# A change to a kernel

A Trainium2 kernel in Tile. Each change is traced through the code before it is run; then its result is given, and at the end why.

## The inputs

From the reference program:

~~~python
kernel_name = 'mk_prb_d1_jaxref_r4_0970cb'
_drawn_inputs = setup_inputs
def setup_inputs(seed: int=0):
    np.random.seed(seed)
    _w = jnp.asarray
    def _L0_attn_setup():
        import jax, jax.numpy as jnp
        import numpy as np
        B, L, D = (2, 512, 256)
        H, HD = (16, 64)
        LD = 64
        key = jax.random.key(seed)
        ks = jax.random.split(key, 6)
        s = lambda fan_in: 1.0 / np.sqrt(fan_in)
        x_bld = jax.random.normal(ks[0], (B, L, D), dtype=jnp.float32)
        Wq = jax.random.normal(ks[1], (D, H, HD), dtype=jnp.float32) * s(D)
        Wkv_down = jax.random.normal(ks[2], (D, LD), dtype=jnp.float32) * s(D)
        Wk_up = jax.random.normal(ks[3], (LD, H, HD), dtype=jnp.float32) * s(LD)
        Wv_up = jax.random.normal(ks[4], (LD, H, HD), dtype=jnp.float32) * s(LD)
        Wout = jax.random.normal(ks[5], (H, HD, D), dtype=jnp.float32) * s(H * HD)
        return {'x_bld': x_bld, 'Wq': Wq, 'Wkv_down': Wkv_down, 'Wk_up': Wk_up, 'Wv_up': Wv_up, 'Wout': Wout}
    _L0_attn_in = _L0_attn_setup()
    def _L0_ffn_setup():
        import jax, jax.numpy as jnp
        import numpy as np
        D_MODEL = 256
        key = jax.random.key(seed)
        k_x, k_w, k_a1, k_a2 = jax.random.split(key, 4)
        x = jax.random.normal(k_x, (4, 512, D_MODEL), dtype=jnp.float32)
        weight = jax.random.normal(k_w, (D_MODEL, D_MODEL), dtype=jnp.float32) * 0.02
        aux_weight1 = jax.random.normal(k_a1, (D_MODEL, D_MODEL), dtype=jnp.float32) * 0.02
        aux_weight2 = jax.random.normal(k_a2, (D_MODEL, D_MODEL), dtype=jnp.float32) * 0.02
        bias = jnp.zeros((D_MODEL,), dtype=jnp.float32)
        return {'x': x, 'weight': weight, 'aux_weight1': aux_weight1, 'aux_weight2': aux_weight2, 'bias': bias}
    _L0_ffn_in = _L0_ffn_setup()
    _d = {'L0_attn_x_bld': _L0_attn_in['x_bld'], 'L0_attn_Wq': _L0_attn_in['Wq'], 'L0_attn_Wkv_down': _L0_attn_in['Wkv_down'], 'L0_attn_Wk_up': _L0_attn_in['Wk_up'], 'L0_attn_Wv_up': _L0_attn_in['Wv_up'], 'L0_attn_Wout': _L0_attn_in['Wout'], 'L0_ffn_weight': _L0_ffn_in['weight'], 'L0_ffn_aux_weight1': _L0_ffn_in['aux_weight1'], 'L0_ffn_aux_weight2': _L0_ffn_in['aux_weight2'], 'L0_ffn_bias': _L0_ffn_in['bias']}
    _x0 = _d['L0_attn_x_bld']
    _d['L0_attn_x_bld'] = jax.random.normal(jax.random.fold_in(jax.random.key(seed), 1), (8, 1024, 256), dtype=_x0.dtype)
    del _x0
    return _d
def setup_inputs(seed=0):
    import zlib
    import numpy as np
    out = dict(_drawn_inputs(seed))
    spreads = {'L0_ffn_bias': (0.0, 0.1)}
    factors = {}
    for name, (base, spread) in spreads.items():
        noise = np.random.default_rng([zlib.crc32(name.encode()), seed]).standard_normal(out[name].shape)
        drawn = base * np.exp(spread * noise) if base else spread * noise
        out[name] = jnp.asarray(drawn.astype(out[name].dtype))
    for name, factor in factors.items():
        out[name] = (out[name] * factor).astype(out[name].dtype)
    return out
~~~

## The kernel

This version passes the check below.

~~~python
import math
from contextlib import ExitStack, nullcontext
import concourse.bass as bass
import concourse.tile as tile
from concourse import mybir
from concourse.masks import make_identity
from concourse._compat import with_exitstack
F32 = mybir.dt.float32
FR = mybir.dt.float32r
F16 = mybir.dt.float16
BF = mybir.dt.bfloat16
I32 = mybir.dt.int32
AF = mybir.ActivationFunctionType
ALU = mybir.AluOpType
AX = mybir.AxisListType
PSUM = bass.MemoryType.PSUM
EPS = 1e-5
POOL_LO = 0.95
HI_DVE = 256
MAN = []
XPB = 2
AB = 2
SB = 2
PB = 4
HB = 4
TB = 4
YB = 2
QB = 2
NM = 4
YN = 4
YTB = 2
MOVE = "sync"
TU = (7.5, 14.5)
AHEAD_Q = 40.0
LAG = 4
POST_BY = 0.6
REST_BY = 3.0
PREP_FROM = 0.05
PREP_BY = 0.45
XSC = 256.0
VSC = 64.0
@with_exitstack
def kernel_body(
    ctx: ExitStack,
    tc: tile.TileContext,
    x: bass.AP,
    wq: bass.AP,
    wdown: bass.AP,
    wkup: bass.AP,
    wvup: bass.AP,
    wout: bass.AP,
    fw: bass.AP,
    fa1: bass.AP,
    fa2: bass.AP,
    fbias: bass.AP,
    out: bass.AP,
):
    nc = tc.nc
    B, L, D = x.shape
    H = wq.shape[1]
    NP = H // 2
    NQ, NY = min(NM, NP), min(YN, NP)
    NG = NP // NY
    NB = L // 128
    NT = L // 512
    assert D == 256 and wq.shape[2] == 64 and wdown.shape[1] == 64
    const = ctx.enter_context(tc.tile_pool(name="const", bufs=1))
    ident = const.tile([128, 128], F32, name="ident")
    make_identity(nc, ident)
    mask = const.tile([128, 1024], BF, name="mask")
    nc.gpsimd.memset(mask, 0.0)
    nc.gpsimd.affine_select(
        out=mask[:, 896:1024],
        in_=mask[:, 896:1024],
        pattern=[[-1, 128]],
        compare_op=ALU.is_ge,
        fill=-3.0e38,
        base=0,
        channel_multiplier=1,
    )
    GH = const.tile([128, 2, NP, 128], F16, name="GH")
    GL = const.tile([128, 2, NP, 128], F16, name="GL")
    VOH = const.tile([128, NP, 256], F16, name="VOH")
    VOL = const.tile([128, NP, 256], F16, name="VOL")
    WDH = const.tile([128, 2, 128], F16, name="WDH")
    WDL = const.tile([128, 2, 128], F16, name="WDL")
    W3H = const.tile([128, 2, 256], F16, name="W3H")
    W3L = const.tile([128, 2, 256], F16, name="W3L")
    BI = const.tile([2, 256], FR, name="BI")
    ON2 = const.tile([2, 128], FR, name="ON2")
    nc.gpsimd.memset(ON2.bitcast(F32), 1.0)
    IT = const.tile([128, 1], F32, name="IT")
    IS = const.tile([128, 1], F32, name="IS")
    T8 = const.tile([128, 1], F32, name="T8")
    OM = const.tile([128, 1], F32, name="OM")
    TS = const.tile([128, 1], F32, name="TS")
    def split(hi, lo, src, scale):
        nc.scalar.activation(hi, src, AF.Identity, scale=scale)
        nc.vector.scalar_tensor_tensor(lo, src, scale, hi, ALU.mult, ALU.subtract)
    ones16 = const.tile([16, 128], F32, name="ones16")
    nc.gpsimd.memset(ones16, 1.0)
    def col(name, n=1, dt=F32):
        return const.tile([128, n], dt, name=name)
    def mag(dst, src):
        nc.vector.tensor_reduce(dst, src, AX.X, ALU.max, apply_absolute_value=True)
    def powers(m, n, name):
        t = col(f"{name}t", n)
        nc.vector.tensor_scalar(t, m, 2.0 ** -40, 2.0 ** 40, ALU.max, ALU.min)
        e = col(f"{name}e", n, I32)
        nc.vector.tensor_scalar(e, t.bitcast(I32), 0x7F800000, None, ALU.bitwise_and)
        iv = col(f"{name}i", n)
        nc.vector.tensor_scalar(iv.bitcast(I32), e, -1, 254 << 23, ALU.mult, ALU.add)
        return e.bitcast(F32), e, iv
    def times(dst, a_, b_, c_):
        nc.vector.tensor_scalar(dst, a_, b_, c_, ALU.mult, ALU.mult)
    def blocks_of_two(bd, pk):
        nc.scalar.copy(bd[0:64, 0:64], pk[0:64, :])
        nc.vector.tensor_copy(bd[64:128, 64:128], pk[64:128, :])
        return bd
    xp = ctx.enter_context(tc.tile_pool(name="xp", bufs=2))
    sp = ctx.enter_context(tc.tile_pool(name="sp", bufs=4))
    ps_x = ctx.enter_context(tc.tile_pool(name="ps_x", bufs=XPB, space=PSUM))
    xb, xn_s, CKH, CKL, VV, XN, QX, Y = {}, {}, {}, {}, {}, {}, {}, {}
    def load(b):
        t = xp.tile([128, NB, 256], F32, tag="x", name="xb")
        xb[b] = t
        nh = NB // 2
        for h in range(2):
            nc.sync.dma_start(
                t[:, h * nh : (h + 1) * nh, :],
                x[b, h * nh * 128 : (h + 1) * nh * 128, :].rearrange(
                    "(n p) d -> p n d", p=128
                ),
            )
    def stats(b, i0, n):
        t = xb[b]
        st = sp.tile([128, NB, 6], F32, tag="bst", name="st", bufs=2)
        mv = sp.tile([128, NB, 2], F32, tag="mv", name="mv", bufs=3)
        for i in range(n):
            nc.vector.bn_stats(st[:, i, :], t[:, i0 + i, :])
            yield
        for i in range(n):
            nc.vector.bn_aggr(mv[:, i, :], st[:, i, :])
        yield
        tl = lambda name: sp.tile([128, NB], F32, tag=name, name=name, bufs=3)[:, 0:n]
        v, r, w = tl("v"), tl("r"), tl("w")
        for i in range(n):
            xn_s[b, i0 + i] = (mv[:, i, 0:1], r[:, i : i + 1])
        nc.vector.tensor_scalar(v, mv[:, 0:n, 1], EPS, None, ALU.add)
        yield
        nc.vector.tensor_scalar(
            r.bitcast(I32), v.bitcast(I32), 1, None, ALU.arith_shift_right
        )
        yield
        nc.vector.tensor_scalar(
            r.bitcast(I32), r.bitcast(I32), -1, 0x5F3759DF, ALU.mult, ALU.add
        )
        nc.vector.tensor_scalar(v, v, -0.5, None, ALU.mult)
        yield
        for _ in range(3):
            nc.vector.tensor_tensor(w, r, r, ALU.mult)
            yield
            nc.vector.tensor_tensor(w, w, v, ALU.mult)
            yield
            nc.vector.scalar_tensor_tensor(r, w, 1.5, r, ALU.add, ALU.mult)
            yield
        nc.vector.tensor_scalar(r, r, XSC, None, ALU.mult)
        yield
    NSTAT = 4 + NB + 1 + 3 + 10
    def prep_x(b, T):
        xn = sp.tile([128, 4, 256], F32, tag="xn", name="xn", bufs=1)
        for k in range(4):
            i = T * 4 + k
            nc.vector.tensor_scalar(
                xn[:, k, :],
                xb[b][:, i, :],
                *xn_s[b, i],
                ALU.subtract,
                ALU.mult,
            )
            yield
        xhl = sp.tile([128, 2, 4, 256], F16, tag="xhl", name="xhl", bufs=1)
        XN[b, T] = xp.tile([128, 2, 4, 2, 128], F16, tag="xN", name="xN")
        nc.scalar.copy(xhl[:, 0, :, :], xn)
        yield
        nc.vector.tensor_tensor(xhl[:, 1, :, :], xn, xhl[:, 0, :, :], ALU.subtract)
        nc.sync.dma_start(
            XN[b, T].rearrange("p s k a t -> p (s k a) t"),
            xhl.rearrange("p s k d -> p (s k d)"),
            transpose=True,
        )
        yield
    with tc.tile_pool(name="wst", bufs=1) as ws, tc.tile_pool(
        name="wrot", bufs=3
    ) as wr, tc.tile_pool(name="wps", bufs=8 - XPB, space=PSUM) as wp:
        wd = ws.tile([128, 2, 2, 64], F32, name="wd")
        wqs = ws.tile([128, 2, H * 64], F32, name="wqs")
        wks = ws.tile([128, H * 64], F32, name="wks")
        for r in range(2):
            nc.scalar.dma_start(wd[:, :, r, :], wdown.rearrange("(a p) c -> p a c", p=128))
        for a in range(2):
            nc.scalar.dma_start(
                wqs[:, a, :], wq[a * 128 : (a + 1) * 128].rearrange("p h k -> p (h k)")
            )
        xb[0] = xp.tile([128, NB, 256], F32, tag="x", name="xb")
        nh = NB // 2
        load_half = lambda h: nc.sync.dma_start(
            xb[0][:, h * nh : (h + 1) * nh, :],
            x[0, h * nh * 128 : (h + 1) * nh * 128, :].rearrange("(n p) d -> p n d", p=128),
        )
        load_half(0)
        for r in range(2):
            nc.sync.dma_start(
                wks[r * 64 : r * 64 + 64, :], wkup.rearrange("c h k -> c (h k)")
            )
        load_half(1)
        for _ in stats(0, 0, nh):
            pass
        for _ in prep_x(0, 0):
            pass
        def over_partitions(m, n, name, pool=wp, tag="wp"):
            p1 = pool.tile([16, 128], F32, tag=tag, name=f"{name}p1")
            nc.tensor.transpose(p1[0:n, :], m, ident)
            m1 = const.tile([16, 1], F32, name=f"{name}m1")
            nc.vector.tensor_reduce(m1[0:n, :], p1[0:n, :], AX.X, ALU.max)
            dg = const.tile([16, 16], F32, name=f"{name}dg")
            nc.vector.tensor_scalar(dg[0:n, 0:n], ident[0:n, 0:n], m1[0:n, :], None, ALU.mult)
            p2 = pool.tile([128, 16], F32, tag=tag, name=f"{name}p2")
            nc.tensor.matmul(p2[:, 0:n], ones16[0:n, :], dg[0:n, 0:n], start=True, stop=True)
            return p2[:, 0:n]
        bdk = [ws.tile([128, 128], F32, name=f"bdk{i}") for i in range(4)]
        for t in bdk:
            nc.gpsimd.memset(t, 0.0)
        def stage(p):
            cs = slice(p * 128, (p + 1) * 128)
            pq = wp.tile([128, 256], F32, tag="wp", name="pq")
            for a in range(2):
                nc.tensor.transpose(pq[:, a * 128 : (a + 1) * 128], wqs[:, a, cs], ident)
            wqt = wr.tile([128, 256], F32, name="wqt")
            nc.scalar.copy(wqt, pq)
            pk = wp.tile([128, 64], F32, tag="wp", name="pk")
            nc.tensor.transpose(pk, wks[0:64, cs], ident[:64, :64])
            return wqt, blocks_of_two(bdk[p % 4], pk)
        def product(p, wqt, bk):
            pg = wp.tile([128, 2, 128], F32, tag="wp", name="pg")
            for a in range(2):
                nc.tensor.matmul(
                    pg[:, a, :], wqt[:, a * 128 : (a + 1) * 128], bk, start=True, stop=True
                )
            return pg
        pt = wp.tile([128, 256], F32, tag="wp", name="pt")
        for a in range(2):
            nc.tensor.transpose(
                pt[:, a * 128 : (a + 1) * 128],
                wd[:, a, :, :].rearrange("p r c -> p (r c)"),
                ident,
            )
        m3 = col("m3", 3)
        mag(m3[:, 0:1], pt)
        mq2 = col("mq2", 2)
        for a in range(2):
            mag(mq2[:, a : a + 1], wqs[:, a, :])
        mag(m3[:, 1:2], wks)
        nc.vector.tensor_reduce(m3[:, 2:3], mq2, AX.X, ALU.max)
        g3 = over_partitions(m3, 3, "g3")
        staged = [stage(0)]
        sc, ec, ic = powers(m3[:, 0:2], 2, "pc")
        sG, eG, iG = powers(g3, 3, "pg")
        wds, gs = col("wds"), col("gs")
        times(gs, iG[:, 1:2], iG[:, 2:3], 2.0 ** 7)
        nc.vector.tensor_scalar(wds, iG[:, 0:1], 2.0 ** 13, None, ALU.mult)
        split(WDH, WDL, wd.rearrange("p a r c -> p a (r c)"), wds)
        di = col("di", 1, I32)
        nc.vector.tensor_tensor(di, ec[:, 0:1], ec[:, 1:2], ALU.subtract)
        nc.vector.tensor_scalar(di, di, 127 << 23, None, ALU.add)
        nc.vector.tensor_tensor(di, di, eG[:, 2:3], ALU.subtract)
        nc.vector.tensor_scalar(di, di, 1, None, ALU.arith_shift_right)
        nc.vector.tensor_scalar(di, di, -(1 << 23), None, ALU.bitwise_and)
        tau, itau = col("tau"), col("itau")
        nc.vector.tensor_scalar(tau.bitcast(I32), di, 127 << 23, None, ALU.add)
        nc.vector.tensor_scalar(itau.bitcast(I32), di, -1, 127 << 23, ALU.mult, ALU.add)
        times(IT, sG[:, 0:1], itau, 2.0 ** -13 / XSC)
        times(IS, sG[:, 0:1], ic[:, 0:1], 2.0 ** -13 / XSC * VSC)
        times(T8, sG[:, 1:2], sG[:, 2:3], 2.0 ** -7 / XSC / 8.0)
        nc.vector.tensor_scalar(T8, T8, tau, None, ALU.mult)
        for p in range(NP):
            if p + 1 < NP:
                staged.append(stage(p + 1))
            split(GH[:, :, p, :], GL[:, :, p, :], product(p, *staged[p]), gs)
    hp = ctx.enter_context(tc.tile_pool(name="hp", bufs=2))
    pp = ctx.enter_context(tc.tile_pool(name="pp", bufs=4))
    ps_s = ctx.enter_context(tc.tile_pool(name="ps_s", bufs=SB, space=PSUM))
    ps_a = ctx.enter_context(tc.tile_pool(name="ps_a", bufs=AB, space=PSUM))
    wrest = ctx.enter_context(tc.tile_pool(name="wrest", bufs=1))
    fws = wrest.tile([128, 2, 256], F32, name="fws")
    a1s = wrest.tile([128, 2, 256], F32, name="a1s")
    a2s = wrest.tile([128, 2, 256], F32, name="a2s")
    bs = wrest.tile([1, 256], F32, name="bs")
    bdv = [wrest.tile([128, 128], F32, name=f"bdv{i}") for i in range(2)]
    for t in bdv:
        nc.gpsimd.memset(t, 0.0)
    wst = xp.tile([128, NB, 256], F32, tag="x", name="wst")
    wvs = wst[0:64, 0 : H // 4, :].rearrange("p a c -> p (a c)")
    wtt, t1 = wst[:, 4:6, :], wst[:, 6:8, :]
    wos = hp.tile([128, NP, 256], F32, tag="y", name="wos", bufs=YB)
    nc.sync.dma_start(wvs, wvup.rearrange("c h k -> c (h k)"))
    nc.sync.dma_start(wos, wout.rearrange("(p h) k o -> (h k) p o", h=2))
    nc.scalar.dma_start(fws, fw.rearrange("(a p) d -> p a d", p=128))
    nc.scalar.dma_start(a1s, fa1.rearrange("(a p) d -> p a d", p=128))
    nc.scalar.dma_start(a2s, fa2.rearrange("(a p) d -> p a d", p=128))
    nc.sync.dma_start(bs, fbias.rearrange("(a d) -> a d", a=1))
    def px(shape, name):
        return ps_x.tile(shape, F32, tag="px", name=name)
    def weights():
        nc.vector.tensor_scalar(wvs, wvs, sc[0:64, 0:1], 1.0 / VSC, ALU.mult, ALU.mult)
        yield
        m2 = col("m2", 2)
        nc.gpsimd.memset(m2, 0.0)
        mag(m2[0:64, 0:1], wvs)
        yield
        mw = col("mw", 2)
        for g in range(2):
            mag(mw[:, g : g + 1], wos[:, g * NP // 2 : (g + 1) * NP // 2, :].rearrange("p a o -> p (a o)"))
            yield
        nc.vector.tensor_reduce(m2[:, 1:2], mw, AX.X, ALU.max)
        sV, eV, iV = powers(over_partitions(m2, 2, "g2", ps_x, "px"), 2, "pv")
        vos = col("vos")
        times(vos, iV[:, 0:1], iV[:, 1:2], 2.0 ** 7)
        times(OM, sV[:, 0:1], sV[:, 1:2], 2.0 ** -7)
        yield
        for p in range(NP):
            pk = px([128, 64], "pk")
            nc.tensor.transpose(pk, wvs[:, p * 128 : (p + 1) * 128], ident[:64, :64])
            bd = blocks_of_two(bdv[p % 2], pk)
            yield
            pv = px([128, 256], "pv")
            nc.tensor.matmul(pv, bd, wos[:, p, :], start=True, stop=True)
            split(VOH[:, p, :], VOL[:, p, :], pv, vos)
            yield
        for a in range(2):
            pw = px([128, 256], "pw")
            for c in range(2):
                nc.tensor.transpose(
                    pw[:, c * 128 : (c + 1) * 128], fws[:, c, a * 128 : (a + 1) * 128], ident
                )
            nc.scalar.copy(wtt[:, a, :], pw)
        yield
        for lhs, rhs, dst, name in ((a1s, wtt, t1, "p1"), (t1, a2s, wtt, "p3")):
            for e in range(2):
                ps = px([128, 256], name)
                for a in range(2):
                    nc.tensor.matmul(
                        ps,
                        lhs[:, a, e * 128 : (e + 1) * 128],
                        rhs[:, a, :],
                        start=(a == 0),
                        stop=(a == 1),
                    )
                nc.scalar.copy(dst[:, e, :], ps)
            yield
        m1 = col("m1")
        mag(m1, wtt.rearrange("p a f -> p (a f)"))
        yield
        sW, eW, iW = powers(over_partitions(m1, 1, "g1", ps_x, "px"), 1, "pw")
        w3s = col("w3s")
        nc.vector.tensor_scalar(w3s, iW, 2.0 ** 13, None, ALU.mult)
        nc.vector.tensor_scalar(TS, sW, 2.0 ** -13 / XSC, None, ALU.mult)
        split(W3H, W3L, wtt, w3s)
        yield
        times(bs, bs, iW[0:1, :], 2.0 ** 13 * XSC)
        bhl = const.tile([1, 2, 256], FR, name="bhl")
        nc.scalar.copy(bhl[:, 0, :], bs)
        nc.vector.tensor_tensor(bhl[:, 1, :], bs, bhl[:, 0, :].bitcast(F32), ALU.subtract)
        for r in range(2):
            nc.sync.dma_start(BI[r : r + 1, :].bitcast(F32), bhl[:, r, :].bitcast(F32))
        yield
        for ii in range(4):
            ffn(0, 0, ii)
            yield
    NREST = 5 + 2 * NP + 1 + 2 + 1 + 1 + 1 + 4
    def prep_c(b, T):
        if T == 0:
            CKH[b] = xp.tile([128, L], F16, tag="ckh", name="ckh")
            CKL[b] = xp.tile([64, L], F16, tag="ckl", name="ckl")
            VV[b] = xp.tile([128, NB, 130], F16, tag="vv", name="vv")
            nc.gpsimd.memset(VV[b], 1.0)
        ckh, ckl, vv = CKH[b], CKL[b], VV[b]
        xH, xL = XN[b, T][:, 0, :, :, :], XN[b, T][:, 1, :, :, :]
        cs = slice(T * 512, (T + 1) * 512)
        ps = ps_x.tile([128, 4, 128], F32, tag="px", name="psc")
        n = 0
        for w_, x_ in ((WDH, xH), (WDH, xL), (WDL, xH)):
            for a in range(2):
                nc.tensor.matmul(
                    ps, w_[:, a, :], x_[:, :, a, :], start=(n == 0), stop=(n == 5)
                )
                n += 1
        pf = ps.rearrange("p k t -> p (k t)")
        nc.scalar.activation(ckh[:, cs], pf, AF.Identity, scale=IT)
        nc.vector.scalar_tensor_tensor(
            ckl[:, cs], pf[0:64, :], IT[0:64, :], ckh[0:64, cs], ALU.mult, ALU.subtract
        )
        yield
        vt = sp.tile([128, 512], F16, tag="vt", name="vt", bufs=1)
        nc.scalar.activation(vt, pf, AF.Identity, scale=IS)
        nc.vector.scalar_tensor_tensor(
            vt[64:128, :], pf[64:128, :], IS[64:128, :], vt[64:128, :], ALU.mult, ALU.subtract
        )
        v2 = sp.tile([128, 4, 2, 64], F16, tag="v2", name="v2", bufs=1)
        nc.sync.dma_start(v2.rearrange("p j t c -> p j (t c)"), vt, transpose=True)
        yield
        yield
        nc.vector.tensor_copy(
            vv[:, T * 4 : T * 4 + 4, :].rearrange("p j (t c) -> p j t c", c=65)[:, :, :, 0:64],
            v2,
        )
    def ffn(b, T, ii):
        xH, xL = XN[b, T][:, 0, :, :, :], XN[b, T][:, 1, :, :, :]
        ps = ps_x.tile([128, 256], F32, tag="px", name="psf")
        n = 0
        for x_, w_ in ((xH, W3H), (xL, W3H), (xH, W3L)):
            for a in range(2):
                nc.tensor.matmul(
                    ps, x_[:, ii, a, :], w_[:, a, :], start=(n == 0), stop=False
                )
                n += 1
        nc.tensor.matmul(ps, ON2, BI, start=False, stop=True)
        th = sp.tile([128, 256], F32, tag="th", name="th", bufs=2)
        nc.scalar.activation(th, ps, AF.Tanh, scale=TS)
        xs = xb[b][:, T * 4 + ii, :]
        nc.gpsimd.tensor_tensor(xs, xs, th, ALU.add)
    def proj_q(b, T, p):
        xH, xL = XN[b, T][:, 0, :, :, :], XN[b, T][:, 1, :, :, :]
        g = p // NQ
        if p % NQ == 0:
            QX[b, T, g] = [
                hp.tile([128, NQ, 512], F16, tag=f"q{i}", name=f"q{i}", bufs=QB)
                for i in range(3)
            ]
        q0, q1, qt = QX[b, T, g]
        ps = ps_x.tile([128, 4, 128], F32, tag="px", name="psq")
        n = 0
        for w_, x_ in ((GH, xH), (GH, xL), (GL, xH)):
            for a in range(2):
                nc.tensor.matmul(
                    ps, w_[:, a, p, :], x_[:, :, a, :], start=(n == 0), stop=(n == 5)
                )
                n += 1
        split(q0[:, p % NQ, :], qt[:, p % NQ, :], ps.rearrange("p k t -> p (k t)"), T8)
        if p % NQ == NQ - 1:
            getattr(nc, MOVE).dma_start(q1[0:64, :, :], q0[64:128, :, :])
            getattr(nc, MOVE).dma_start(q1[64:128, :, :], qt[64:128, :, :])
            getattr(nc, MOVE).dma_start(q0[64:128, :, :], qt[0:64, :, :])
        yield
    GROUPS = (
        [(((0, 0), (1, 128), (2, 384), (3, 768)), ((3, 2), (1, 0)))],
        [
            (((4, 0), (7, 640)), ((4,), (7,))),
            (((5, 0), (6, 768)), ((5,), (6,))),
        ],
    )
    class Group:
        pass
    def scores(unit, h, gi):
        b, T, p = unit
        q = QX[b, T, p // NQ][h]
        pieces, tiles = GROUPS[T][gi]
        off = dict(pieces)
        k = Group()
        k.unit, k.h, k.pieces = unit, h, pieces
        k.width = sum((i + 1) * 128 for i, _ in pieces)
        k.P = pp.tile([128, 1664], F32, tag="P", name="P", bufs=PB)
        for ti, tl in enumerate(tiles):
            ps = ps_s.tile([128, 1024], F32, tag="ps", name="pss")
            nm = sp.tile([128, 2], F32, tag="nm", name="nm", bufs=8)
            for a, i in enumerate(tl):
                n = (i + 1) * 128
                qs = slice((i % 4) * 128, (i % 4 + 1) * 128)
                v = ps[:, a * 512 : a * 512 + n]
                for c in range(0, n, 512):
                    e = min(c + 512, n)
                    nc.tensor.matmul(
                        v[:, c:e], q[:, p % NQ, qs], CKH[b][:, c:e], start=True, stop=False
                    )
                    nc.tensor.matmul(
                        v[:, c:e], q[0:64, p % NQ, qs], CKL[b][:, c:e], start=False, stop=True
                    )
            for a, i in enumerate(tl):
                n = (i + 1) * 128
                v = ps[:, a * 512 : a * 512 + n]
                nc.vector.tensor_tensor_reduce(
                    out=k.P[:, off[i] : off[i] + n],
                    in0=v,
                    in1=mask[:, 1024 - n : 1024],
                    scale=-1.0,
                    scalar=3.0e38,
                    op0=ALU.add,
                    op1=ALU.min,
                    accum_out=nm[:, a : a + 1],
                )
                P = k.P[:, off[i] : off[i] + n]
                nc.scalar.activation(P, P, AF.Exp, bias=nm[:, a : a + 1], scale=-1.0)
            yield ti, len(tiles)
        W = k.width
        hl = pp.tile([128, 2, 1664], F16, tag="hl", name="hl", bufs=HB)
        k.t = pp.tile([128, 26, 128], F16, tag="hlt", name="hlt", bufs=TB)
        flat = hl.rearrange("p a c -> p (a c)")
        hi, lo = flat[:, 0:W], flat[:, W : 2 * W]
        wh = W - HI_DVE
        nc.scalar.copy(hi[:, :wh], k.P[:, :wh])
        if HI_DVE:
            nc.vector.tensor_copy(hi[:, wh:], k.P[:, wh:W])
        wp_ = int(W * POOL_LO) // 64 * 64
        nc.gpsimd.tensor_tensor(lo[:, :wp_], k.P[:, :wp_], hi[:, :wp_], ALU.subtract)
        if wp_ < W:
            nc.vector.tensor_tensor(lo[:, wp_:], k.P[:, wp_:W], hi[:, wp_:], ALU.subtract)
        nb = W // 128
        nc.sync.dma_start(k.t[:, : 2 * nb, :], flat[:, : 2 * W], transpose=True)
        k.nb = nb
        fifo.append(k)
    accs = {}
    fifo = []
    todo = []
    def weighted(k, i, o):
        b, T, p = k.unit
        vv = VV[b]
        key = (k.unit, k.h)
        if key not in accs:
            accs[key] = [ps_a.tile([128, 4, 66], F32, tag="acc", name="acc"), 0]
        rec = accs[key]
        acc = rec[0]
        ii = i % 4
        for j in range(i + 1):
            hi = k.t[:, o // 128 + j, :]
            lo = k.t[:, k.nb + o // 128 + j, :]
            f = rec[1] == 0
            rec[1] += 1
            l = rec[1] == 16 * T + 10
            nc.tensor.matmul(acc[:, ii, 0:65], hi, vv[:, j, 0:65], start=f, stop=False)
            nc.tensor.matmul(acc[:, ii, 0:64], hi, vv[:, j, 65:129], start=False, stop=False)
            nc.tensor.matmul(acc[:, ii, 0:65], lo, vv[:, j, 0:65], start=False, stop=l)
        if l:
            g = p // NY
            if (b, T, g) not in Y:
                Y[b, T, g] = hp.tile([128, 4, 2 * NY, 64], F32, tag="y", name="y", bufs=YB)
            rl = sp.tile([128, 4], F32, tag="rl", name="rl", bufs=2)
            nc.vector.reciprocal(rl, acc[:, :, 64])
            nc.vector.tensor_tensor(
                Y[b, T, g][:, :, 2 * (p % NY) + k.h, :],
                acc[:, :, 0:64],
                rl.unsqueeze(2).to_broadcast([128, 4, 64]),
                ALU.mult,
            )
            del accs[key]
            done[b, T, g] = done.get((b, T, g), 0) + 1
    def halve(b, T, g, ii, yt):
        yf = Y[b, T, g][:, ii, :, :].rearrange("p h c -> p (h c)")
        ps = ps_x.tile([128, NY, 128], F32, tag="px", name="psy")
        for k in range(NY):
            nc.tensor.transpose(ps[:, k, :], yf[:, k * 128 : (k + 1) * 128], ident)
        nc.scalar.copy(yt[:, 0, :, :], ps)
        nc.vector.tensor_tensor(yt[:, 1, :, :], ps, yt[:, 0, :, :], ALU.subtract)
    def posts(k):
        hidx, g = divmod(k, NG)
        b, T = halves[hidx]
        yts = []
        for step in range(5):
            if step < 4:
                yts.append(hp.tile([128, 2, NY, 128], F16, tag="yt", name="yt", bufs=YTB))
                halve(b, T, g, step, yts[-1])
                yield
            if step == 0:
                continue
            y0, i = yts[step - 1], T * 4 + step - 1
            po = ps_x.tile([128, 256], F32, tag="px", name="pso")
            n = 0
            for p in range(NY):
                for a, w_ in ((0, VOH), (0, VOL), (1, VOH)):
                    nc.tensor.matmul(
                        po,
                        y0[:, a, p, :],
                        w_[:, g * NY + p, :],
                        start=(n == 0),
                        stop=(n == 3 * NY - 1),
                    )
                    n += 1
            xs = xb[b][:, i, :]
            nc.vector.scalar_tensor_tensor(xs, po, OM, xs, ALU.mult, ALU.add)
            if hidx == len(halves) - 1 and g == NG - 1:
                nc.sync.dma_start(out[b, i * 128 : (i + 1) * 128, :], xs)
            yield
        if hidx < len(halves) - 1 and g == NG - 1:
            nc.sync.dma_start(
                out[b, T * 512 : (T + 1) * 512, :].rearrange("(k p) d -> p k d", p=128),
                xb[b][:, T * 4 : T * 4 + 4, :],
            )
    units = [(b, T, p) for b in range(B) for T in range(NT) for p in range(NP)]
    halves = [(b, T) for b in range(B) for T in range(NT)]
    NU = len(units)
    done = {}
    def prep(hidx):
        b, T = halves[hidx]
        if T == 0 and b:
            load(b)
            for _ in range(4):
                yield
            yield from stats(b, 0, NB)
        if hidx == 1:
            yield from stats(0, NB // 2, NB // 2)
        if hidx:
            yield from prep_x(b, T)
        yield from prep_c(b, T)
        yield
        if hidx:
            srest.to(1.0)
        for ii in range(4 if hidx else 0):
            ffn(b, T, ii)
            yield
    tu = [0.0]
    for b_, T_, p_ in units:
        tu.append(tu[-1] + TU[T_])
    class Stream:
        def __init__(self, make, at, cost, need=None):
            self.make, self.at, self.cost, self.need = make, at, cost, need
            self.u, self.k, self.g, self.total = 0, 0, None, len(at) - 1
        def pos(self):
            u = self.u
            if u == self.total:
                return self.at[u]
            return self.at[u] + (self.at[u + 1] - self.at[u]) * min(0.999, self.k / self.cost(u))
        def to(self, target):
            while self.u < self.total and self.pos() < target - 1e-6:
                if self.g is None:
                    if self.need:
                        self.need(self.u)
                    self.g = self.make(self.u)
                try:
                    self.k += next(self.g) or 1
                except StopIteration:
                    self.g = None
                    self.u += 1
                    self.k = 0
    NPREP = lambda i: 14 + (NSTAT if halves[i][1] == 0 else 0)
    NPOST = 8
    sprep = Stream(prep, list(range(len(halves) + 1)), NPREP)
    tq = [tu[u // NQ * NQ] - AHEAD_Q - (NQ - 1 - u % NQ) * TU[units[u][1]] for u in range(NU)]
    tq[0:NQ] = [tu[u] - 4.0 for u in range(NQ)]
    tq.append(tu[NU])
    for u in range(NU - 1, -1, -1):
        tq[u] = min(tq[u], tq[u + 1])
    sq = Stream(lambda u: proj_q(*units[u]), tq, lambda u: 1, lambda u: sprep.to(u // NP + 1))
    spost = Stream(posts, list(range(len(halves) * NG + 1)), lambda i: NPOST)
    srest = Stream(lambda u: weights(), [0, 1], lambda u: NREST)
    def products(step, steps, lag):
        while fifo and (lag < 0 or fifo[0].seq <= len(seqs) - lag):
            k = fifo.pop(0)
            todo.extend((k, i, o) for i, o in k.pieces)
        n = -(-len(todo) // (steps - step))
        for _ in range(n):
            weighted(*todo.pop(0))
    seqs = []
    sprep.to(1)
    ET = mybir.EngineType
    man = (
        tc.manual_schedule(engines={getattr(ET, e) for e in MAN}) if MAN else nullcontext()
    )
    with man:
        for u in range(NU):
            hidx, p = divmod(u, NP)
            T = units[u][1]
            while sq.u < (u // NQ * NQ + NQ if u >= NQ else u + 1):
                sq.to(tq[sq.u + 1] + 1e-3)
            ng = len(GROUPS[T])
            s = 0
            for h in range(2):
                for gi in range(ng):
                    for ti, nt in scores(units[u], h, gi):
                        s += 1
                        f = s / (2 * ng * nt)
                        sq.to(tu[u] + (tu[u + 1] - tu[u]) * f)
                        srest.to(min(1.0, (u + f) / REST_BY))
                        hf = (p + f) / NP
                        gy = u // NY
                        if gy:
                            srest.to(1.0)
                        if gy and done.get(halves[(gy - 1) // NG] + ((gy - 1) % NG,), 0) == 2 * NY:
                            spost.to(gy - 1 + min(1.0, (u % NY + f) / NY / POST_BY))
                        if hidx + 1 < len(halves):
                            sprep.to(
                                hidx
                                + 1
                                + min(1.0, max(0.0, hf - PREP_FROM) / (PREP_BY - PREP_FROM))
                            )
                        products(ti, nt, LAG)
                    seqs.append(0)
                    fifo[-1].seq = len(seqs)
        products(0, 1, -1)
        srest.to(1.0)
        spost.to(len(halves) * NG)
_INS = [
    "L0_attn_x_bld",
    "L0_attn_Wq",
    "L0_attn_Wkv_down",
    "L0_attn_Wk_up",
    "L0_attn_Wv_up",
    "L0_attn_Wout",
    "L0_ffn_weight",
    "L0_ffn_aux_weight1",
    "L0_ffn_aux_weight2",
    "L0_ffn_bias",
]
_OUTS = [((8, 1024, 256), "float32")]
def kernel(**inputs):
    import numpy as _np
    import concourse.bacc as _bacc
    import concourse.tile as _tile
    from concourse import mybir as _mybir
    from concourse.bass_utils import run_bass_kernel_spmd as _run
    nc = _bacc.Bacc("TRN2", target_bir_lowering=False, num_devices=1)
    arrays, args = {}, []
    for name in _INS:
        a = _np.ascontiguousarray(inputs[name])
        arrays[f"in_{name}_dram"] = a
        args.append(
            nc.dram_tensor(
                f"in_{name}_dram", a.shape, _mybir.dt.from_np(a.dtype), kind="ExternalInput"
            ).ap()
        )
    for i, (shape, dtype) in enumerate(_OUTS):
        dt = _mybir.dt.from_np(_np.dtype(dtype))
        args.append(nc.dram_tensor(f"out_{i}_dram", shape, dt, kind="ExternalOutput").ap())
    with _tile.TileContext(nc, schedule_with_timeline_sim=True) as tc:
        kernel_body(tc, *args)
    r = _run(nc, [arrays], core_ids=[0])
    got = tuple(r.results[0][f"out_{i}_dram"] for i in range(len(_OUTS)))
    return got[0]
~~~

## The check

Each version is built for the chip and then run in the instruction-level simulator with its race detector on. The run must end, and the outputs must be finite and agree with the reference within bounds. A version can fail by a data race, a semaphore race, a deadlock, NaN or inf, wrong values, a read of memory that it has not written, or a refusal by the build. The simulator fills memory that was never written with NaN and refuses most reads of bytes that still belong to an earlier tile. Tile gives a tile its slot at its first write; tiles of one tag take their slots in the order in which the code first writes them, while other ready work may be reordered; a deadlock over slots is found when the kernel is built.

## Change 1, to the kernel above

~~~diff
--- before.py
+++ after.py
@@ -32,9 +32,12 @@
 MOVE = "sync"
 TU = (7.5, 14.5)
 AHEAD_Q = 40.0
+Q_BY = 0.7
 LAG = 4
 POST_BY = 0.6
 REST_BY = 3.0
+FFN_FROM = 0.4
+FFN_BY = 0.95
 PREP_FROM = 0.05
 PREP_BY = 0.45
 XSC = 256.0
@@ -190,6 +193,7 @@
             transpose=True,
         )
         yield
+    wst = xp.tile([128, NB, 256], F32, tag="x", name="wst")
     with tc.tile_pool(name="wst", bufs=1) as ws, tc.tile_pool(
         name="wrot", bufs=3
     ) as wr, tc.tile_pool(name="wps", bufs=8 - XPB, space=PSUM) as wp:
@@ -299,7 +303,6 @@
     bdv = [wrest.tile([128, 128], F32, name=f"bdv{i}") for i in range(2)]
     for t in bdv:
         nc.gpsimd.memset(t, 0.0)
-    wst = xp.tile([128, NB, 256], F32, tag="x", name="wst")
     wvs = wst[0:64, 0 : H // 4, :].rearrange("p a c -> p (a c)")
     wtt, t1 = wst[:, 4:6, :], wst[:, 6:8, :]
     wos = hp.tile([128, NP, 256], F32, tag="y", name="wos", bufs=YB)
@@ -374,10 +377,7 @@
         for r in range(2):
             nc.sync.dma_start(BI[r : r + 1, :].bitcast(F32), bhl[:, r, :].bitcast(F32))
         yield
-        for ii in range(4):
-            ffn(0, 0, ii)
-            yield
-    NREST = 5 + 2 * NP + 1 + 2 + 1 + 1 + 1 + 4
+    NREST = 5 + 2 * NP + 1 + 2 + 1 + 1 + 1
     def prep_c(b, T):
         if T == 0:
             CKH[b] = xp.tile([128, L], F16, tag="ckh", name="ckh")
@@ -611,10 +611,9 @@
             yield from prep_x(b, T)
         yield from prep_c(b, T)
         yield
-        if hidx:
-            srest.to(1.0)
-        for ii in range(4 if hidx else 0):
-            ffn(b, T, ii)
+    def ffns(hidx):
+        for ii in range(4):
+            ffn(*halves[hidx], ii)
             yield
     tu = [0.0]
     for b_, T_, p_ in units:
@@ -640,16 +639,21 @@
                     self.g = None
                     self.u += 1
                     self.k = 0
-    NPREP = lambda i: 14 + (NSTAT if halves[i][1] == 0 else 0)
+    NPREP = lambda i: 10 + (NSTAT if halves[i][1] == 0 else 0)
     NPOST = 8
     sprep = Stream(prep, list(range(len(halves) + 1)), NPREP)
-    tq = [tu[u // NQ * NQ] - AHEAD_Q - (NQ - 1 - u % NQ) * TU[units[u][1]] for u in range(NU)]
+    tq = []
+    for u in range(NU):
+        u0 = u // NQ * NQ
+        t = max(tu[u0] - AHEAD_Q, tu[max(u0 - (QB - 1) * NQ, 0)])
+        tq.append(t + (tu[u0] - t) * Q_BY * (u - u0) / NQ)
     tq[0:NQ] = [tu[u] - 4.0 for u in range(NQ)]
     tq.append(tu[NU])
     for u in range(NU - 1, -1, -1):
         tq[u] = min(tq[u], tq[u + 1])
     sq = Stream(lambda u: proj_q(*units[u]), tq, lambda u: 1, lambda u: sprep.to(u // NP + 1))
     spost = Stream(posts, list(range(len(halves) * NG + 1)), lambda i: NPOST)
+    sffn = Stream(ffns, list(range(len(halves) + 1)), lambda i: 4, lambda i: srest.to(1.0))
     srest = Stream(lambda u: weights(), [0, 1], lambda u: NREST)
     def products(step, steps, lag):
         while fifo and (lag < 0 or fifo[0].seq <= len(seqs) - lag):
@@ -685,6 +689,7 @@
                             srest.to(1.0)
                         if gy and done.get(halves[(gy - 1) // NG] + ((gy - 1) % NG,), 0) == 2 * NY:
                             spost.to(gy - 1 + min(1.0, (u % NY + f) / NY / POST_BY))
+                        sffn.to(hidx + min(1.0, max(0.0, hf - FFN_FROM) / (FFN_BY - FFN_FROM)))
                         if hidx + 1 < len(halves):
                             sprep.to(
                                 hidx
~~~

### Trace

1. The hunks, in order.
   - Constants `Q_BY`, `FFN_FROM` and `FFN_BY` are added. They are pacing numbers only.
   - `wst = xp.tile(..., tag="x")` moves ahead of the weight pools and ahead of `xb[0] = xp.tile(...)`. Tag "x" has 2 slots.
   - `weights()` loses its four `ffn(0, 0, ii)` calls, and `NREST` drops by 4.
   - `prep` loses its `srest.to(1.0)` and its ffn loop. A new generator `ffns(hidx)` is driven by a new stream `sffn`. It touches tag "px", tag "th", `XN`, `W3H`, `W3L`, `BI`, `TS` and `xb`.
   - `NPREP` goes from 14 to 10.
   - `tq` gets a new formula, which moves the tracing of `proj_q` (tags q0, q1, q2 with `QB = 2`).
   - The main loop gains `sffn.to(...)` between `spost.to` and `sprep.to`.

2. Does the moved `wst` disturb the slots of tag "x"? The `tile()` call writes nothing. The first write to `xb[0]` is `load_half(0)`, while the first write to `wst` is `nc.sync.dma_start(wvs, ...)`, still after the weight block. The order of first writes stays xb[0], wst, xb[1], xb[2]. `xp` is opened before both places, so the name and pool are valid there. The views `wvs`, `wtt` and `t1` are still formed after the call. No one reads `wst` before `wvs` arrives by DMA, and `wtt` is filled by `nc.scalar.copy(wtt[:, a, :], pw)` before the products.

3. Is `wst` released before xb[1] needs its slot? `load(1)` is in `prep(2)`, traced in half 1, so at u >= 8. `srest.to((u+f)/3)` finishes `weights()` by u = 3, and `if gy: srest.to(1.0)` repeats that from u = 4. The last use, `split(W3H, W3L, wtt, w3s)`, is therefore earlier. xb[2] is loaded in half 3, and the last access to xb[0] is the store of half 1, traced in half 2. Closed.

4. Are the operands of `ffn` written before the first call? At u = 3, f = 0.5 (two groups, four steps for one unit at T=0 are f = 0.25 multiples), hf = (3+0.25)/8 = 0.406 exceeds 0.4, so `sffn` starts there at the earliest. Its `need` is `srest.to(1.0)`, so `TS`, `W3H`, `W3L` and both rows of `BI` are traced first. `ON2` is memset at the top. Correction to the step count: with T=0, `GROUPS[0]` has one group of two tiles, so f runs 0.25, 0.5, 0.75, 1; the first step of u = 3 already starts it. `srest` reached 1.0 at u+f = 3, so nothing nests in a running generator.

5. Does each half finish its ffn before its rows are stored? Target is `hidx + min(1, (hf-0.4)/0.55)`. At p = 7, f = 1, hf = 1 gives the cap 1, so the target is hidx+1. After four yields pos is hidx+0.999, below the target; the next call ends the generator and u becomes hidx+1. All four blocks are added by the end of half hidx. The store for half hidx belongs to k = 2*hidx+1, whose `spost.to(gy-1+...)` needs gy = 2*hidx+2, the first group of half hidx+1. Middle case hidx = 7: ffn ends at u = 63, and the store comes at u >= 64. Last case hidx = 15: ffn ends at u = 127, and the stores come from the final `spost.to(32)`. No store precedes an add.

6. Does an add corrupt raw x that a later reader needs? `stats` and `prep_x` read `xb`. For half 0, ffn writes blocks 0 to 3, while `stats(0, NB // 2, NB // 2)` and `prep_x(0, 1)` read blocks 4 to 7. For half 1, ffn writes 4 to 7 at hf > 0.4 of half 1, and `prep(1)` was complete at hf = 0.45 of half 0. For b >= 1, `stats(b, 0, NB)` reads all eight blocks in the half before. `posts` of g = 0 may now precede or interleave with ffn on one block. Both are additions in place, on VectorE and GpSimd; Tile orders accesses to one tile, and a changed float32 addition order is only rounding.

7. Does `XN` live long enough? Tag "xN" has two slots. XN of half h is now read late in half h, though no later than hf 0.95. XN of h+2 is first written in `prep(h+2)`, in half h+1. Could `sq` pull `prep` forward through `sprep.to(u // NP + 1)`? That needs `proj_q` for half h+2 to be traced in half h; step 8 gives the times.

8. `tq` by numbers: tu[4]=30, tu[8]=60, tu[12]=118, tu[16]=176.
   - Group at 4: t = max(-10, 0) = 0, so entries are 0, 5.25, 10.5, 15.75.
   - Entries 0 to 3 start as -4, 3.5, 11, 18.5; the backward minimum makes them -4, 0, 0, 0.
   - Group at 8: t = max(20, 30) = 30, up to 45.75. Group at 12: t = 78. Group at 16: t = 136, inside u = 13.
   - Group at 20: t = max(166, 176) = 176.
   
   At u = 0 the while loop calls `sq.to(0.001)`: units 0, 1, 2, 3 run, then pos = 0 also runs unit 4, stopping at 5.24. That opens two q groups, which two slots hold. Half 2 is projected no earlier than half 1, so step 7 closes.

9. Can a q group take a slot whose readers are not yet traced? The group at 8 reuses group 0's slot. At u = 3, f = 1 the target is 30, and pos 30 is not below 30-1e-6, so it waits for u = 4, after all scores of units 0 to 3. The clamp `tu[max(u0 - (QB - 1) * NQ, 0)]` gives this for every group, and the 40-unit term only makes it later. Is a group complete before use? Its last entry is at 0.525 of the span from t to tu[u0], and the while loop also enforces it. At u = 4, unit 7 is finished at pos 29.986, so sq.u = 8 and the while loop is not entered. All closed.

10. Other slots. `ffn` takes one "px" bank, drained by Tanh in the same call, so `ffns` holds no bank across a yield; "th" is drained by the GpSimd add, whose operands are SBUF. The first matmul has `start=True` in its own bank. `prep` now yields 6 + 3 + 1 = 10 beyond the stats, matching `NPREP`. Calling `prep` without `srest` loses only the ordering for ffn, which `need` restores. Tile sizes and pools do not grow.

11. Weighing: every moved access keeps its writer earlier and its slot alive. The riskiest is the late `ffn` add against the output store, closed by the target reaching hidx+1 at the end of each half. Next is q-slot reuse, closed by the clamp. Any remaining risk is in how the scheduler orders ready work. The forecast is a pass.

Verdict before the run: it passes the check (chance of passing: 90 in 100).

### Result

The version passed the check.

## Why change 1 passed

A near version deadlocked:

~~~text
DeadlockException: Deadlock detected!
Tile xb_5543 (needed by I-5544, InstDMACopy from kernel.py::131) is waiting for a slot of tag 'x' of pool 'xp' (bufs=2); all of that tag's slots are held by xb_112, xb_1765.
Tile xN_3684 (needed by I-3687, InstDmaTransposeAnt from kernel.py::189) is waiting for a slot of tag 'xN' (without tag= or offset=, a tile's tag is its name) of pool 'xp' (bufs=2); all of that tag's slots are held by xN_2579, xN_504.
Tile vv_10178 (needed by I-10179, InstMemset from kernel.py::385) is waiting for a slot of tag 'vv' (without tag= or offset=, a tile's tag is its name) of pool 'xp' (bufs=2); all of that tag's slots are held by vv_2622, vv_6400.
[cut]
~~~

From that version to this one:

~~~diff
--- before.py
+++ after.py
@@ -33,4 +33,5 @@
 TU = (7.5, 14.5)
 AHEAD_Q = 40.0
+Q_BY = 0.7
 LAG = 4
 POST_BY = 0.6
@@ -642,5 +643,9 @@
     NPOST = 8
     sprep = Stream(prep, list(range(len(halves) + 1)), NPREP)
-    tq = [tu[u // NQ * NQ] - AHEAD_Q - (NQ - 1 - u % NQ) * TU[units[u][1]] for u in range(NU)]
+    tq = []
+    for u in range(NU):
+        u0 = u // NQ * NQ
+        t = max(tu[u0] - AHEAD_Q, tu[max(u0 - (QB - 1) * NQ, 0)])
+        tq.append(t + (tu[u0] - t) * Q_BY * (u - u0) / NQ)
     tq[0:NQ] = [tu[u] - 4.0 for u in range(NQ)]
     tq.append(tu[NU])
~~~

The tightest place is tag "xN", two slots, now that `ffn` reads `XN` late in its half. `proj_q` of a half pulls in its preparation through `sprep.to(u // NP + 1)`, so an early `tq` can bring forward the first write of a third `xN` tile.

The near version's `tq` subtracts `AHEAD_Q` and up to three times `TU` with no clamp. For unit 24 it gives 236 - 40 - 43.5 = 152.5. At u = 14, f = 0.5 the target is 154.25, so `prep(3)` is traced there. `sffn` stood at three of half 1's four blocks (last target 1.722, from f = 0.375). The fourth comes later but still reads half 1's `XN`. Half 3's "px" tiles come first in the tag and wait for half 3's `xN`, whose slot that block keeps; the block's own "px" tile waits behind them.

The message fits: `xN_3684` waits while `xN_504` and `xN_2579` hold both slots, likely halves 3, 1 and 2, since the old `tq` also pulls `prep(1)` in at u = 0. The other two lines likely follow.

Here `tu[max(u0 - (QB - 1) * NQ, 0)]` puts unit 24 at tu[20] = 206, in half 2, after half 1's `ffn` has ended. The rule comes from the check's slot text and the message.

On a chip. No chip run of this version is shown, and a pass in the simulator leaves that open.

The trace in hindsight. The forecast was right. Steps 7 and 8 decided it: step 7 asked whether `sq` could pull `prep` forward, and step 8 computed the new times. Its examples stop at group 20; the tightest case, unit 24 at 206 in half 2, was left to the general clamp in step 9.

Step 4 is false in "at u = 3, f = 0.5 (two groups, four steps for one unit at T=0": hf = 0.406 belongs to f = 0.25, and T=0 has one group of two tiles. The step corrects this itself.

Step 11 ranks the output store first, while the near run shows the `xN` slot to be the fragile place. The pass settles the doubts about stores, q slots and scheduling for the checker only.

To carry over. When a last reader of a double-buffered tile is moved later, compute for every kind of group when a look-ahead stream first writes the tile that reuses its slot, and check that all old readers, including those sharing an ordered PSUM tag, are traced before it.
